# A change to a kernel

A Trainium2 kernel in raw Bass. Each change is traced through the code before it is run; then its result is given, and at the end why.

## The inputs

The reference program's inputs, by name, type and shape:

~~~text
x: float32 [3125, 256]
src: int32 [53125]
dst: int32 [53125]
L0_gnn_ln1_w: float32 [256]
L0_gnn_ln1_b: float32 [256]
L0_gnn_ln2_w: float32 [256]
L0_gnn_ln2_b: float32 [256]
L0_gnn_wq: float32 [256, 256]
L0_gnn_bq: float32 [256]
L0_gnn_wk: float32 [256, 256]
L0_gnn_bk: float32 [256]
L0_gnn_wv: float32 [256, 256]
L0_gnn_bv: float32 [256]
L0_gnn_wskip: float32 [256, 256]
L0_gnn_bskip: float32 [256]
L0_gnn_w1: float32 [256, 512]
L0_gnn_b1: float32 [512]
L0_gnn_w2: float32 [512, 256]
L0_gnn_b2: float32 [256]
L0_ffn_Wr: float32 [256, 8]
L0_ffn_br: float32 [8]
L0_ffn_W1: float32 [8, 256, 512]
L0_ffn_b1: float32 [8, 512]
L0_ffn_W2: float32 [8, 512, 256]
L0_ffn_b2: float32 [8, 256]
L0_ffn_gamma: float32 [256]
L0_ffn_beta: float32 [256]
L1_gnn_W1: float32 [256, 256]
L1_gnn_b1: float32 [256]
L1_gnn_W2: float32 [256, 256]
L1_gnn_b2: float32 [256]
L1_gnn_a: float32 [1]
L1_ffn_Wr: float32 [256, 8]
L1_ffn_br: float32 [8]
L1_ffn_ln_g: float32 [8, 256]
L1_ffn_ln_b: float32 [8, 256]
L1_ffn_W1: float32 [8, 256, 1024]
L1_ffn_b1: float32 [8, 1024]
L1_ffn_W2: float32 [8, 1024, 256]
L1_ffn_b2: float32 [8, 256]
~~~

## The kernel

This version passes the check below. Parts that the changes do not touch are left out, as marked.

~~~python
from contextlib import ExitStack
import math
import concourse.bass as bass
from concourse import mybir
F32 = mybir.dt.float32
F16 = mybir.dt.float16
BF16 = mybir.dt.bfloat16
I32 = mybir.dt.int32
ALU = mybir.AluOpType
ACT = mybir.ActivationFunctionType
AX = mybir.AxisListType.X
P = 128
N = 3125
D = 256
KD = D // P
E = 53125
HEADS = 4
C = D // HEADS
NT = (N + P - 1) // P
TAIL = N - (NT - 1) * P
EC = (E + P - 1) // P
RING = 8
ET = ((E + NT * (P - 1)) // P + RING) // RING * RING
EXPERTS = 8
EPS = 1e-5
FAR = 1e30
GT = 5
# ... lines 28 to 33 stand in the diff
def flat(ap):
    return ap.rearrange("p o d -> p (o d)")
class Scope:
    def __init__(self, nc, ctx, tag):
        self.nc, self.ctx, self.tag = nc, ctx, tag
        self.sems = []
        ctx.callback(self.end)
    def end(self):
        if self.sems:
            self.nc.clear_and_free_semaphores(self.sems)
            self.nc.all_engine_barrier()
    def sb(self, name, shape, dt=F32):
        return self.ctx.enter_context(self.nc.sbuf_tensor(f"{name}_{self.tag}", shape, dt))
    def ps(self, name, shape, dt=F32):
        return self.ctx.enter_context(self.nc.psum_tensor(f"{name}_{self.tag}", shape, dt))
    def sem(self, name):
        self.sems.append(self.nc.alloc_semaphore(f"{name}_{self.tag}"))
        return self.sems[-1]
def chained(dve, sem):
    step = [0]
    def then(ins):
        step[0] += 1
        ins.then_inc(sem, 1)
        dve.wait_ge(sem, step[0])
    return then
def row(dram, n=D):
    return dram.rearrange("(o d) -> o d", o=1).to_broadcast([P, n])
def constants(nc, sc):
    c = {"iota_t": sc.sb("iota_t", [P, ET], F16), "iota_l": sc.sb("iota_l", [P, P], F16),
         "iota_lf": sc.sb("iota_lf", [P, P]), "iota_b": sc.sb("iota_b", [P, NT]), "iota_tf": sc.sb("iota_tf", [1, ETX]),
         "iota_e": sc.sb("iota_e", [P, EXPERTS]), "below": sc.sb("below", [P, P]), "ones": sc.sb("ones", [P, P]),
         "real": sc.sb("real", [P, P]), "ident": sc.sb("ident", [P, P]), "ident_b": sc.sb("ident_b", [P, P], BF16),
         "ones_b": sc.sb("ones_b", [P, P], BF16)}
    with ExitStack() as inner:
        filled = Scope(nc, inner, "const").sem("filled")
        block = inner.enter_context(nc.Block())
        @block.gpsimd
        def _(pool):
            for name, n in (("iota_t", ET), ("iota_l", P), ("iota_lf", P), ("iota_b", NT), ("iota_tf", ETX)):
# ... lines 73 to 82 left out
            for name, ones in (("ident", "ones"), ("ident_b", "ones_b")):
# ... lines 84 to 86 left out
def load_nodes(nc, x, X):
    with ExitStack() as ctx:
        sc = Scope(nc, ctx, "load")
        cleared, loaded = sc.sem("cleared"), sc.sem("loaded")
        block = ctx.enter_context(nc.Block())
        @block.vector
        def _(dve):
            nc.vector.memset(X[:, NT - 1, :], 0.0).then_inc(cleared, 1)
        @block.sync
        def _(sp):
            sp.dma_start(X[:, 0:NT - 1, :], x[0:(NT - 1) * P, :].rearrange("(b p) d -> p b d", p=P)).then_inc(loaded, 16)
            sp.wait_ge(cleared, 1)
            sp.dma_start(X[0:TAIL, NT - 1, :], x[(NT - 1) * P:N, :]).then_inc(loaded, 16)
            sp.wait_ge(loaded, 32)
def store_nodes(nc, X, out):
    with ExitStack() as ctx:
        stored = Scope(nc, ctx, "store").sem("stored")
# ... lines 104 to 109 left out
def sort_edges(nc, tag, key, other, consts, local_of, other_of, bucket_of):
    with ExitStack() as ctx:
        sc = Scope(nc, ctx, tag)
# ... lines 113 to 124 left out
        first = sc.sb("first", [P, NT])
# ... lines 126 to 135 left out
        begun = running[0:1, :, :].rearrange("p b j -> p (b j)")[:, 0:NT * (ETX // 2)].rearrange("p (t b) -> p t b", b=NT)
        ps = [sc.ps(f"sorted{k}", [P, 512]) for k in range(3)]
        ps_before = sc.ps("before", [P, NT])
        ps_total = sc.ps("total", [P, NT])
        loaded, padded, chain = sc.sem("loaded"), sc.sem("padded"), sc.sem("chain")
        counted, summed = sc.sem("counted"), sc.sem("summed")
        onehots, onehots_used = sc.sem("onehots"), sc.sem("onehots_used")
        full = E // EC
        block = ctx.enter_context(nc.Block())
        @block.sync
        def _(sp):
            sp.wait_ge(padded, 2)
            for dram, tile in ((key, key_i), (other, oth_i)):
                sp.dma_start(tile[0:full, :], dram[0:full * EC].rearrange("(p j) -> p j", j=EC)).then_inc(loaded, 16)
                sp.dma_start(tile[full:full + 1, 0:E - full * EC],
                             dram[full * EC:E].rearrange("(p j) -> p j", p=1)).then_inc(loaded, 16)
        @block.vector
        def _(dve):
# ... lines 154 to 178 left out
            nc.vector.tensor_tensor(count[:, 1:NT], upto[:, 1:NT], upto[:, 0:NT - 1], ALU.subtract).then_inc(counted, 1)
# ... lines 180 to 204 left out
            nc.vector.sem_inc(onehots_used, 2)
            with dve.Fori(0, EC // 2) as i:
                for u in range(2):
                    j = i * 2 + u
                    dve.wait_ge(onehots_used, j + 1)
                    nc.vector.tensor_scalar(in_tile[:, u, :], consts["iota_t"][:, :], tile_f[:, at(j)], None,
                                            ALU.is_equal).then_inc(onehots, 1)
                    for k in range(3):
                        nc.vector.tensor_scalar(in_lane[:, u, k, :], consts["iota_l"][:, :], lane_f[:, at(j)],
                                                pay[:, k, at(j)], ALU.is_equal, ALU.mult).then_inc(onehots, 1)
# ... lines 215 to 220 left out
        def _(pe):
            pe.wait_ge(counted, 1)
            nc.tensor.matmul(ps_before[:, :], consts["below"][:, :], count[:, :], start=True, stop=True)
            nc.tensor.matmul(ps_total[:, :], consts["ones"][:, :], count[:, :], start=True, stop=True).then_inc(summed, 1)
            for k in range(3):
                nc.tensor.matmul(ps[k][:, 0:ET], zl[:, :], zr[:, :], start=True, stop=False, skip_group_check=True)
            with pe.Fori(0, EC // 2) as i:
                for u in range(2):
                    pe.wait_ge(onehots, i * 8 + (4 * u + 4))
                    for k in range(3):
                        mm = nc.tensor.matmul(ps[k][:, 0:ET], in_lane[:, u, k, :], in_tile[:, u, :],
                                              start=False, stop=False, skip_group_check=True)
                    mm.then_inc(onehots_used, 1)
def layer_norm(nc, tag, src, dst, gamma=None, beta=None, add_to=None):
    with ExitStack() as ctx:
        sc = Scope(nc, ctx, tag)
# ... lines 237 to 242 left out
        loaded, chain, deviated = sc.sem("loaded"), sc.sem("chain"), sc.sem("deviated")
        stats_done, aggregated, scaled = sc.sem("stats_done"), sc.sem("aggregated"), sc.sem("scaled")
# ... lines 245 to 251 left out
        def _(act):
            act.wait_ge(aggregated, NT + 1)
            nc.scalar.activation(rstd[:, :], moments[:, :, 1], ACT.Sqrt, bias=eps[:, 0:1]).then_inc(deviated, 1)
        @block.vector
        def _(dve):
            nc.vector.memset(eps[:, :], EPS).then_inc(aggregated, 1)
            with dve.Fori(0, NT) as t:
                nc.vector.bn_stats(flat(stats[:, at(t), :]), flat(src[:, at(t), :])).then_inc(stats_done, 1)
# ... lines 260 to 265 left out
            with dve.Fori(0, NT) as t:
                nc.vector.tensor_scalar(flat(dst[:, at(t), :]), flat(src[:, at(t), :]),
                                        flat(moments[:, at(t), 0:1]), rstd[:, at(t)],
                                        ALU.subtract, ALU.mult).then_inc(scaled, 1)
# ... lines 270 to 281 left out
def small_phase(nc, tag, row_dram, work):
    with ExitStack() as ctx:
        sc = Scope(nc, ctx, tag)
        r = sc.sb("r", [P, D])
        loaded, chain = sc.sem("loaded"), sc.sem("chain")
# ... lines 287 to 299 left out
def project(nc, tag, consts, source, weights, bias_rows, width, steps, handle, stores):
    with ExitStack() as ctx:
        sc = Scope(nc, ctx, tag)
        placed = sc.sb("placed", [P, 2, D])
        turned = sc.sb("turned", [P, 2, D])
        W = sc.sb("W", [P, KD, width])
        biases = sc.sb("biases", [P, width])
        ps_turn = [sc.ps(f"turn{u}", [P, D]) for u in range(2)]
        out = [sc.ps(f"out{u}", [P, max(width, 512) if width > 256 else width]) for u in range(2)]
        loaded, stored = sc.sem("loaded"), sc.sem("stored")
        pool_placed, pe_turned, act_turned = sc.sem("pool_placed"), sc.sem("pe_turned"), sc.sem("act_turned")
        pe_projected, dve_handled = sc.sem("pe_projected"), sc.sem("dve_handled")
# ... lines 312 to 324 left out
        def _(pool):
            def body(t0, n):
                for u in range(n):
                    pool.wait_ge(pe_turned, t0 * 2 + (u + 1) * 2)
                    nc.gpsimd.tensor_copy(placed[:, u, :], flat(source[:, at(t0 + u), :])).then_inc(pool_placed, 1)
            in_pairs(pool, body)
        @block.tensor
        def _(pe):
            nc.tensor.sem_inc(pe_turned, 4)
            nc.tensor.sem_inc(pe_projected, 2)
            pe.wait_ge(loaded, 16 * (len(weights) + len(bias_rows)))
            def body(t0, n):
                for u in range(n):
                    pe.wait_ge(pool_placed, t0 + (u + 1))
                    pe.wait_ge(act_turned, t0 + (u + 1))
                    for k in range(KD):
                        nc.tensor.transpose(ps_turn[u][:, k * P:(k + 1) * P], placed[:, u, k * P:(k + 1) * P],
                                            consts["ident"][:, :]).then_inc(pe_turned, 1)
                for u in range(n):
                    pe.wait_ge(act_turned, t0 + (u + 3))
                    pe.wait_ge(dve_handled, t0 * steps + (u + 1) * steps)
                    for c0 in range(0, width, 512):
                        w = min(512, width - c0)
                        for k in range(KD):
                            mm = nc.tensor.matmul(out[u][:, c0:c0 + w], turned[:, u, k * P:(k + 1) * P],
                                                  W[:, k, c0:c0 + w], start=(k == 0), stop=(k == KD - 1))
                    mm.then_inc(pe_projected, 1)
            in_pairs(pe, body)
        @block.scalar
        def _(act):
            nc.scalar.sem_inc(act_turned, 2)
            def body(t0, n):
                for u in range(n):
                    act.wait_ge(pe_turned, t0 * 2 + (u + 3) * 2)
                    act.wait_ge(pe_projected, t0 + (u + 1))
                    nc.scalar.activation(turned[:, u, :], ps_turn[u][:, :], ACT.Copy).then_inc(act_turned, 1)
            in_pairs(act, body)
        @block.vector
        def _(dve):
            nc.vector.sem_inc(dve_handled, 2 * steps)
# ... lines 365 to 375 left out
def turn_nodes(nc, tag, consts, source, dest):
    with ExitStack() as ctx:
        sc = Scope(nc, ctx, tag)
        placed = sc.sb("placed", [P, 2, D])
        ps_turn = [sc.ps(f"turn{u}", [P, D]) for u in range(2)]
        pool_placed, pe_turned, act_turned = sc.sem("pool_placed"), sc.sem("pe_turned"), sc.sem("act_turned")
        block = ctx.enter_context(nc.Block())
        @block.gpsimd
        def _(pool):
            def body(t0, n):
                for u in range(n):
                    pool.wait_ge(pe_turned, t0 * 2 + (u + 1) * 2)
                    nc.gpsimd.tensor_copy(placed[:, u, :], flat(source[:, at(t0 + u), :])).then_inc(pool_placed, 1)
            in_pairs(pool, body)
        @block.tensor
        def _(pe):
            nc.tensor.sem_inc(pe_turned, 4)
            def body(t0, n):
                for u in range(n):
                    pe.wait_ge(pool_placed, t0 + (u + 1))
                    pe.wait_ge(act_turned, t0 + (u + 1))
                    for k in range(KD):
                        nc.tensor.transpose(ps_turn[u][:, k * P:(k + 1) * P], placed[:, u, k * P:(k + 1) * P],
                                            consts["ident"][:, :]).then_inc(pe_turned, 1)
            in_pairs(pe, body)
        @block.scalar
        def _(act):
            nc.scalar.sem_inc(act_turned, 2)
            def body(t0, n):
                for u in range(n):
                    act.wait_ge(pe_turned, t0 * 2 + (u + 3) * 2)
                    nc.scalar.activation(dest[:, :, at((t0 + u) * P, P)], ps_turn[u][:, :].rearrange("p (k n) -> p k n", k=KD),
                                         ACT.Copy).then_inc(act_turned, 1)
# ... lines 409 to 415 stand in the diff
    return [eng.alloc_register(f"{name}{n}") for n in range(BATCH)]
def load_buckets(eng, regs, bucket_of, start):
    eng.load(regs, bucket_of[0:1, at(start, BATCH)])
    return [eng.snap(r, min_val=0, max_val=NT - 1) for r in regs]
def done(eng, sem, i, s, lag=0):
    eng.wait_ge(sem, i * STEPS + (s + 1 + AHEAD - lag))
# ... lines 422 to 433 stand in the diff
                            local_of[:, at(t, n), None].to_broadcast(shape), ALU.is_equal).then_inc(made, 1)
def attention_scores(nc, consts, k_table, Q3, edges, scores, most):
    local_of, other_of, bucket_of = edges
    with ExitStack() as ctx:
        sc = Scope(nc, ctx, "score")
# ... lines 439 to 450 stand in the diff
        gathered = [sc.sem(f"gathered{r}") for r in range(RING)]
        indexed, begun, cleared = sc.sem("indexed"), sc.sem("begun"), sc.sem("cleared")
        dve_onehot, pe_turned, act_turned, act_away = (sc.sem(s) for s in ("dve_onehot", "pe_turned", "act_turned", "act_away"))
        pe_q, dve_product, dve_score, act_kept = (sc.sem(s) for s in ("pe_q", "dve_product", "dve_score", "act_kept"))
        dve_upper, dve_halves, pe_all, dve_most, dve_merged = (sc.sem(s) for s in (
            "dve_upper", "dve_halves", "pe_all", "dve_most", "dve_merged"))
        block = ctx.enter_context(nc.Block())
        @block.gpsimd
        def _(pool):
            gather_rows(nc, pool, k_table, rows, index, indexed, begun, gathered)
        @block.scalar
# ... lines 462 to 489 stand in the diff
                nc.tensor.sem_inc(s, AHEAD)
            def turn(i, s):
                u = s % 2
                done(pe, dve_onehot, i, s)
                done(pe, act_away, i, s, 2)
                for g in range(STEP):
                    tr = nc.tensor.transpose(ps_turn[u][:, g * P:(g + 1) * P], onehot[:, u, g, :], consts["ident"][:, :])
                tr.then_inc(pe_turned, 1)
            regs = bucket_registers(pe, "pe_score")
            def take_q(i, s, buckets):
                u = s % 2
                done(pe, act_turned, i, s)
                done(pe, dve_product, i, s, 2)
# ... lines 503 to 509 stand in the diff
            def spread(i, s):
                u = s % 2
                done(pe, act_away, i, s)
                done(pe, dve_halves, i, s)
# ... lines 514 to 520 stand in the diff
                            c = g * HEADS + h
                            mm = nc.tensor.matmul(ps_all[u][:, g, h * P:(h + 1) * P],
# ... lines 523 to 537 stand in the diff
                nc.vector.sem_inc(s, AHEAD)
            nc.vector.memset(most[:, :, :], -FAR).then_inc(cleared, 1)
            dve.wait_ge(cleared, 1)
            def onehots(i, s):
# ... lines 542 to 608 stand in the diff
            gather_rows(nc, pool, v_table, rows, index, indexed, begun, gathered)
        @block.scalar
# ... lines 611 to 709 stand in the diff
        sc = Scope(nc, ctx, tag)
        rows = sc.sb("rows", [P, RING, D + 1])
        index = sc.sb("index", [P, RING], I32)
        onehot = sc.sb("onehot", [P, 2, STEP, P])
# ... lines 714 to 733 stand in the diff
            pe.wait_ge(cleared, 2)
            with pe.Fori(0, ET // RING) as i:
# ... lines 736 to 742 stand in the diff
                        mm = nc.tensor.matmul(ps_sum[u][g][:, 0:D + 1], onehot[:, u, g, :], rows[:, r, :], start=True, stop=True)
                    mm.then_inc(pe_summed, 1)
# ... lines 745 to 751 stand in the diff
            def onehots(i, s):
                done(dve, pe_summed, i, s, 2)
                make_onehot(nc, consts, onehot[:, s % 2, :, :], local_of, i * RING + s * STEP, STEP, dve_onehot)
            regs = bucket_registers(dve, f"dve_{tag}")
            onehots(0, 0)
            with dve.Fori(0, ET // RING) as i:
# ... lines 758 to 764 stand in the diff
        none = sc.sb("none", [P, NT, HEADS])
        chain = sc.sem("chain")
        block = ctx.enter_context(nc.Block())
        @block.vector
        def _(dve):
            then = chained(dve, chain)
            den = total[:, :, D:AW]
            then(nc.vector.tensor_scalar(none[:, :, :], den, 0.0, None, ALU.is_equal))
            then(nc.vector.tensor_tensor(none[:, :, :], none[:, :, :], den, ALU.add))
            then(nc.vector.reciprocal(none[:, :, :], none[:, :, :]))
            for h in range(HEADS):
                part = total[:, :, h * C:(h + 1) * C]
                then(nc.vector.tensor_tensor(part, part, none[:, :, h:h + 1].to_broadcast([P, NT, C]), ALU.mult))
            then(nc.vector.tensor_tensor(skip[:, :, :], skip[:, :, :], total[:, :, 0:D], ALU.add))
            then(nc.vector.tensor_tensor(X[:, :, :], X[:, :, :], skip[:, :, :], ALU.add))
def divide_by_count(nc, tag, total, table=None, bias=None, slope=None, residual=None, dest=None, add_to=None):
    with ExitStack() as ctx:
        sc = Scope(nc, ctx, tag)
        inv = sc.sb("inv", [P, NT])
        some = sc.sb("some", [P, NT])
        b_row = sc.sb("b_row", [P, D])
        a = sc.sb("a", [P, 1])
        low = sc.sb("low", [P, NT, D]) if dest is not None or add_to is not None else None
        loaded, chain, divided, stored = sc.sem("loaded"), sc.sem("chain"), sc.sem("divided"), sc.sem("stored")
        block = ctx.enter_context(nc.Block())
        @block.sync
        def _(sp):
            if table is not None:
                sp.wait_ge(divided, 1)
                sp.dma_start(table.rearrange("(b p) d -> p b d", p=P), total[:, :, 0:D]).then_inc(stored, 16)
                sp.wait_ge(stored, 16)
            else:
                sp.dma_start(b_row[:, :], row(bias)).then_inc(loaded, 16)
                sp.dma_start(a[:, :], row(slope, 1)).then_inc(loaded, 16)
        @block.vector
        def _(dve):
            then = chained(dve, chain)
            count = total[:, :, D]
# ... lines 803 to 805 left out
            then(nc.vector.tensor_tensor(inv[:, :], inv[:, :], some[:, :], ALU.mult))
            body = total[:, :, 0:D]
            then(nc.vector.tensor_tensor(body, body, inv[:, :, None].to_broadcast([P, NT, D]), ALU.mult))
            if table is not None:
                nc.vector.sem_inc(divided, 1)
                return
            dve.wait_ge(loaded, 32)
            then(nc.vector.tensor_tensor(body, body, b_row[:, None, :].to_broadcast([P, NT, D]), ALU.add))
            if residual is not None:
                then(nc.vector.tensor_tensor(body, body, residual[:, :, :], ALU.add))
            then(nc.vector.tensor_scalar(low[:, :, :], body, 0.0, a[:, 0:1], ALU.min, ALU.mult))
            if dest is not None:
                then(nc.vector.scalar_tensor_tensor(out=dest[:, :, :], in0=body, scalar=0.0, in1=low[:, :, :],
                                                    op0=ALU.max, op1=ALU.add))
            else:
                then(nc.vector.scalar_tensor_tensor(out=body, in0=body, scalar=0.0, in1=low[:, :, :],
                                                    op0=ALU.max, op1=ALU.add))
                then(nc.vector.tensor_tensor(add_to[:, :, :], add_to[:, :, :], body, ALU.add))
def top_two(nc, sc, then, consts, probs, T):
    found = []
    left = probs
    for n in range(2):
        best = sc[f"best{n}"]
        first = sc[f"first{n}"]
        one = sc[f"one{n}"]
        wide = [P, T, EXPERTS]
        names = consts["iota_e"][:, None, :].to_broadcast(wide)
# ... lines 833 to 850 left out
def softmax_steps(nc, dve, then, peak, sums, x, T, exp_asked, exp_done, n):
    shape = [P, T, x.shape[2]]
    then(nc.vector.tensor_reduce(peak[:, :], x[:, :, :], AX, ALU.max))
    nc.vector.tensor_tensor(x[:, :, :], x[:, :, :], peak[:, :, None].to_broadcast(shape), ALU.subtract).then_inc(exp_asked, 1)
# ... lines 855 to 858 left out
def route_all(nc, consts, U, Wr, br, chosen, gate):
    capacity = float(math.ceil(N * 1.25 / EXPERTS))
    with ExitStack() as ctx:
        sc = Scope(nc, ctx, "route")
# ... lines 863 to 872 left out
        total = sc.ps("total", [P, D])
        loaded, chain, summed = sc.sem("loaded"), sc.sem("chain"), sc.sem("summed")
        exp_asked, exp_done = sc.sem("exp_asked"), sc.sem("exp_done")
# ... lines 876 to 881 left out
        def _(pe):
            nc.tensor.matmul(total[:, :], consts["real"][:, :], U[:, NT - 1, :], start=True, stop=False)
            for t in range(NT - 1):
                mm = nc.tensor.matmul(total[:, :], consts["ones"][:, :], U[:, t, :], start=False, stop=(t == NT - 2))
            mm.then_inc(summed, 1)
        @block.scalar
        def _(act):
            for n, x in enumerate((rw, rw, two)):
                act.wait_ge(exp_asked, n + 1)
                nc.scalar.activation(x[:, :, :], x[:, :, :], ACT.Exp).then_inc(exp_done, 1)
# ... lines 892 to 913 left out
def route_each(nc, consts, logits, br, gate):
    with ExitStack() as ctx:
        sc = Scope(nc, ctx, "each")
# ... lines 917 to 919 left out
        loaded, chain, exp_asked, exp_done = sc.sem("loaded"), sc.sem("chain"), sc.sem("exp_asked"), sc.sem("exp_done")
# ... lines 921 to 926 left out
        def _(act):
            act.wait_ge(exp_asked, 1)
            nc.scalar.activation(logits[:, :, :], logits[:, :, :], ACT.Exp).then_inc(exp_done, 1)
# ... lines 930 to 942 left out
def feed_forward(nc, tag, uT, acc, F, experts, params, gate, chosen=None, affine=None):
# ... lines 944 to 947 left out
    with ExitStack() as ctx:
        sc = Scope(nc, ctx, tag)
# ... lines 950 to 967 left out
        def each(eng, body, before=None, after=None):
# ... lines 969 to 1022 left out
        def _(pe):
# ... lines 1024 to 1027 left out
            def body(s, e, g, step):
                pe.wait_ge(pool_x, step * xs + xs)
                for j in range(J):
                    pe.wait_ge(act_h, step * J + (j + 1))
                    for a in range(2):
                        for k in range(KD):
                            mm = nc.tensor.matmul(ps_h[j % 2][:, a, 0:half], w1[s][:, k, j * P:(j + 1) * P],
# ... lines 1035 to 1037 left out
                for v in range(GT):
                    pe.wait_ge(dve_part, step * GT + (v + 1 if v == 0 else v))
                    for j in range(J):
                        mm = nc.tensor.matmul(ps_y[v % 2][:, :], hid[:, j, v * P:(v + 1) * P], w2[s][:, j, :],
# ... lines 1042 to 1045 left out
        def _(act):
# ... lines 1047 to 1050 left out
            def body(s, e, g, step):
                for j in range(J):
                    act.wait_ge(pe_h, step * J + (j + 3))
                    nc.scalar.activation(hid[:, j, :].rearrange("p (a n) -> p a n", a=2), ps_h[j % 2][:, :, 0:half], ACT.Gelu,
                                         bias=b1c[s][:, j:j + 1]).then_inc(act_h, 1)
            each(act, body, before)
        @block.vector
        def _(dve):
# ... lines 1059 to 1064 left out
            def body(s, e, g, step):
                for v in range(GT):
# ... lines 1067 to 1070 left out
                    cur = flat(acc[:, at(g * GT + v), :])
# ... lines 1072 to 1077 left out
def program(nc, x, src, dst, ln1_w, ln1_b, ln2_w, ln2_b, wq, bq, wk, bk, wv, bv, wskip, bskip, w1, b1, w2, b2,
# ... lines 1079 to 1081 left out
    with ExitStack() as ctx:
# ... lines 1083 to 1090 left out
        X = keep.sb("X", [P, NT, D])
        U = keep.sb("U", [P, NT, D])
        load_nodes(nc, x, X)
        layer_norm(nc, "ln_x0", X, U)
        with ExitStack() as part:
            loc = Scope(nc, part, "att")
            Q3 = loc.sb("Q3", [P, NT, 3 * D], BF16)
            with ExitStack() as inner:
                kv = Scope(nc, inner, "kv")
                H, K, V = kv.sb("H", [P, NT, D]), kv.sb("K", [P, NT, D]), kv.sb("V", [P, NT, D])
                layer_norm(nc, "ln_1", U, H, ln1_w, ln1_b)
                q, rest = kv.sb("q", [P, 2, D]), kv.sb("rest", [P, 2, D])
                def handle(u, t, ps, biases, then, settle):
# ... lines 1104 to 1107 left out
                    cur = flat(U[:, at(t), :])
# ... lines 1109 to 1123 left out
            scores = loc.sb("scores", [P, ETX, HEADS])
            most = loc.sb("most", [P, NT, HEADS])
# ... lines 1126 to 1131 left out
            total = loc.sb("total", [P, NT, AW])
# ... lines 1133 to 1151 left out
        with ExitStack() as part:
            loc = Scope(nc, part, "hyper")
            H, total = loc.sb("H", [P, NT, D]), loc.sb("total", [P, NT, AW])
# ... lines 1155 to 1203 left out
~~~

## The check

Each version is built for the chip and then run in the instruction-level simulator with its race detector on. The run must end, and the outputs must be finite and agree with the reference within bounds. A version can fail by a data race, a semaphore race, a deadlock, NaN or inf, wrong values, a read of memory that it has not written, or a refusal by the build. The simulator fills memory that was never written with NaN and refuses most reads of bytes that still belong to an earlier tile.

## Change 1, to the kernel above

~~~diff
--- before.py
+++ after.py
@@ -28,6 +28,7 @@
 GROUPS = NT // GT
 GW = GT * P
 ETX = ET + RING
+BANK = 512
 AW = D + HEADS
 def at(i, n=1):
     return bass.ds(i, n)
@@ -409,7 +410,9 @@
             in_pairs(act, body)
 STEP = 2
 STEPS = RING // STEP
-AHEAD = 2
+AHEAD = 4
+EARLY = 3
+SLOTS = 4
 LEAD = 4
 BATCH = 12
 def bucket_registers(eng, name):
@@ -422,12 +425,13 @@
 def gather_rows(nc, pool, table, rows, index, indexed, begun, gathered):
     with pool.Fori(0, ET // RING) as i:
         for r in range(RING):
-            pool.wait_ge(indexed, i * RING + (r + 1))
-            nc.gpsimd.sem_inc(begun, 1)
+            if r % STEP == 0:
+                pool.wait_ge(indexed, i * STEPS + (r // STEP + 1))
+                nc.gpsimd.sem_inc(begun, 1)
             pool.indirect_dma_start(rows[:, r, 0:D], None, table,
                                     bass.IndirectOffsetOnAxis(ap=index[:, r:r + 1], axis=0)).then_inc(gathered[r], 16)
-def copy_index(nc, act, index, other_of, t, r, indexed):
-    nc.scalar.activation(index[:, r:r + 1], other_of[:, at(t)], ACT.Copy).then_inc(indexed, 1)
+def copy_index(nc, index, other_of, t, s, indexed):
+    nc.scalar.activation(index[:, s * STEP:(s + 1) * STEP], other_of[:, at(t, STEP)], ACT.Copy).then_inc(indexed, 1)
 def make_onehot(nc, consts, onehot, local_of, t, n, made):
     shape = [P, n, P]
     nc.vector.tensor_tensor(onehot, consts["iota_lf"][:, None, :].to_broadcast(shape),
@@ -439,12 +443,12 @@
         rows = sc.sb("rows", [P, RING, D])
         index = sc.sb("index", [P, RING], I32)
         onehot = sc.sb("onehot", [P, 2, STEP, P])
-        turned = sc.sb("turned", [P, 2, STEP, P], BF16)
-        away = sc.sb("away", [P, 2, STEP, P], BF16)
+        turned = sc.sb("turned", [P, SLOTS, STEP, P], BF16)
+        away = sc.sb("away", [P, SLOTS, STEP, P], BF16)
         product = sc.sb("product", [P, STEP, D])
         score = sc.sb("score", [P, 2, STEP, HEADS])
         halves = sc.sb("halves", [P, 2, 2, STEP * HEADS], BF16)
-        tile_most = sc.sb("tile_most", [P, STEP, HEADS])
+        tile_most = sc.sb("tile_most", [P, 2, STEP, HEADS])
         ps_turn = [sc.ps(f"turn{u}", [P, STEP * P]) for u in range(2)]
         ps_q = [sc.ps(f"q{u}", [P, STEP * D]) for u in range(2)]
         ps_all = [sc.ps(f"all{u}", [P, STEP, HEADS * P]) for u in range(2)]
@@ -462,28 +466,27 @@
         def _(act):
             for s in (act_turned, act_away, act_kept):
                 nc.scalar.sem_inc(s, AHEAD)
-            for r in range(RING):
-                copy_index(nc, act, index, other_of, r, r, indexed)
+            for s in range(STEPS):
+                copy_index(nc, index, other_of, s * STEP, s, indexed)
             def turn(i, s):
-                u = s % 2
+                u, v = s % 2, s % SLOTS
                 done(act, pe_turned, i, s)
-                done(act, pe_q, i, s, 2)
-                nc.scalar.activation(turned[:, u, :, :].rearrange("p g e -> p (g e)"), ps_turn[u][:, :],
+                done(act, pe_q, i, s, SLOTS)
+                nc.scalar.activation(turned[:, v, :, :].rearrange("p g e -> p (g e)"), ps_turn[u][:, :],
                                      ACT.Copy).then_inc(act_turned, 1)
-                done(act, pe_all, i, s, 2)
-                nc.scalar.activation(away[:, u, :, :].rearrange("p g e -> p (g e)"), ps_turn[u][:, :], ACT.Copy, bias=-FAR,
+                done(act, pe_all, i, s, SLOTS)
+                nc.scalar.activation(away[:, v, :, :].rearrange("p g e -> p (g e)"), ps_turn[u][:, :], ACT.Copy, bias=-FAR,
                                      scale=FAR).then_inc(act_away, 1)
-            turn(0, 0)
-            turn(0, 1)
+            for s in range(EARLY):
+                turn(0, s)
             with act.Fori(0, ET // RING) as i:
                 for s in range(STEPS):
                     done(act, dve_product, i, s)
-                    for g in range(STEP):
-                        copy_index(nc, act, index, other_of, i * RING + (s * STEP + g + RING), s * STEP + g, indexed)
+                    copy_index(nc, index, other_of, i * RING + (s * STEP + RING), s, indexed)
                     done(act, dve_score, i, s)
                     nc.scalar.activation(scores[:, at(i * RING + s * STEP, STEP), :], score[:, s % 2, :, :],
                                          ACT.Copy).then_inc(act_kept, 1)
-                    turn(i, s + 2)
+                    turn(i, s + EARLY)
         @block.tensor
         def _(pe):
             for s in (pe_turned, pe_q, pe_all):
@@ -503,7 +506,7 @@
                 for g in range(STEP):
                     b = buckets[s * STEP + g]
                     for part in range(3):
-                        mm = nc.tensor.matmul(ps_q[u][:, g * D:(g + 1) * D], turned[:, u, g, :],
+                        mm = nc.tensor.matmul(ps_q[u][:, g * D:(g + 1) * D], turned[:, s % SLOTS, g, :],
                                               Q3[:, at(b), part * D:(part + 1) * D].rearrange("p o d -> p (o d)"),
                                               start=(part == 0), stop=(part == 2))
                 mm.then_inc(pe_q, 1)
@@ -514,7 +517,7 @@
                 done(pe, dve_most, i, s, 2)
                 for g in range(STEP):
                     nc.tensor.matmul(ps_all[u][:, g, :].rearrange("p (h e) -> p h e", h=HEADS), consts["ident_b"][:, :],
-                                     away[:, u, g, None, :].to_broadcast([P, HEADS, P]), start=True, stop=False,
+                                     away[:, s % SLOTS, g, None, :].to_broadcast([P, HEADS, P]), start=True, stop=False,
                                      skip_group_check=True)
                     for h in range(HEADS):
                         for part in range(2):
@@ -523,15 +526,15 @@
                                                   halves[:, u, part, c:c + 1].to_broadcast([P, P]), consts["ident_b"][:, :],
                                                   start=False, stop=(h == HEADS - 1 and part == 1), skip_group_check=True)
                 mm.then_inc(pe_all, 1)
-            turn(0, 0)
-            turn(0, 1)
+            for s in range(EARLY):
+                turn(0, s)
             take_q(0, 0, load_buckets(pe, regs, bucket_of, LEAD))
             with pe.Fori(0, ET // RING) as i:
                 buckets = load_buckets(pe, regs, bucket_of, i * RING + LEAD)
                 for s in range(STEPS):
                     take_q(i, s + 1, buckets)
                     spread(i, s)
-                    turn(i, s + 2)
+                    turn(i, s + EARLY)
         @block.vector
         def _(dve):
             for s in (dve_onehot, dve_product, dve_score, dve_upper, dve_halves, dve_most):
@@ -542,67 +545,83 @@
                 done(dve, pe_turned, i, s, 2)
                 make_onehot(nc, consts, onehot[:, s % 2, :, :], local_of, i * RING + s * STEP, STEP, dve_onehot)
             def multiply(i, s):
-                u = s % 2
                 done(dve, pe_q, i, s)
                 for g in range(STEP):
                     dve.wait_ge(gathered[s * STEP + g], i * 16 + 16)
                 done(dve, dve_score, i, s, 1)
-                nc.vector.tensor_tensor(product[:, :, :].rearrange("p g d -> p (g d)"), ps_q[u][:, :],
+                nc.vector.tensor_tensor(product[:, :, :].rearrange("p g d -> p (g d)"), ps_q[s % 2][:, :],
                                         rows[:, s * STEP:(s + 1) * STEP, :].rearrange("p g d -> p (g d)"),
                                         ALU.mult).then_inc(dve_product, 1)
+            def sum_up(i, s):
                 done(dve, dve_product, i, s)
                 done(dve, act_kept, i, s, 2)
-                nc.vector.tensor_reduce(score[:, u, :, :], product[:, :, :].rearrange("p g (h c) -> p g h c", h=HEADS), AX,
-                                        ALU.add).then_inc(dve_score, 1)
+                nc.vector.tensor_reduce(score[:, s % 2, :, :], product[:, :, :].rearrange("p g (h c) -> p g h c", h=HEADS),
+                                        AX, ALU.add).then_inc(dve_score, 1)
+            def upper_half(i, s):
                 done(dve, dve_score, i, s)
                 done(dve, pe_all, i, s, 2)
-                full = score[:, u, :, :].rearrange("p g h -> p (g h)")
-                nc.vector.tensor_copy(halves[:, u, 0, :], full).then_inc(dve_upper, 1)
+                nc.vector.tensor_copy(halves[:, s % 2, 0, :],
+                                      score[:, s % 2, :, :].rearrange("p g h -> p (g h)")).then_inc(dve_upper, 1)
+            def lower_half(i, s):
                 done(dve, dve_upper, i, s)
-                nc.vector.tensor_tensor(halves[:, u, 1, :], full, halves[:, u, 0, :], ALU.subtract).then_inc(dve_halves, 1)
-            regs = bucket_registers(dve, "dve_score")
-            def find_most(i, s, buckets):
+                nc.vector.tensor_tensor(halves[:, s % 2, 1, :], score[:, s % 2, :, :].rearrange("p g h -> p (g h)"),
+                                        halves[:, s % 2, 0, :], ALU.subtract).then_inc(dve_halves, 1)
+            def find_most(i, s):
                 u = s % 2
                 done(dve, pe_all, i, s)
-                nc.vector.tensor_reduce(tile_most[:, :, :], ps_all[u][:, :, :].rearrange("p g (h e) -> p g h e", h=HEADS),
+                nc.vector.tensor_reduce(tile_most[:, u, :, :], ps_all[u][:, :, :].rearrange("p g (h e) -> p g h e", h=HEADS),
                                         AX, ALU.max).then_inc(dve_most, 1)
-                done(dve, dve_most, i, s)
-                for g in range(STEP):
-                    b = buckets[LEAD + s * STEP + g]
-                    cur = flat(most[:, at(b), :])
-                    nc.vector.tensor_tensor(cur, cur, tile_most[:, g, :], ALU.max).then_inc(dve_merged, 1)
-                    dve.wait_ge(dve_merged, i * RING + (s * STEP + g + 1))
+            def merge(i, s, g, buckets):
+                if g == 0:
+                    done(dve, dve_most, i, s)
+                cur = flat(most[:, at(buckets[LEAD + s * STEP + g]), :])
+                dve.wait_ge(dve_merged, i * RING + (s * STEP + g + RING))
+                nc.vector.tensor_tensor(cur, cur, tile_most[:, s % 2, g, :], ALU.max).then_inc(dve_merged, 1)
+            regs = bucket_registers(dve, "dve_score")
             def round_of(i, first=False):
                 buckets = load_buckets(dve, regs, bucket_of, i * RING)
                 for s in range(STEPS):
+                    merging = s > 1 or not first
                     multiply(i, s)
+                    if merging:
+                        merge(i, s - 2, 0, buckets)
+                    sum_up(i, s)
+                    if merging:
+                        merge(i, s - 2, 1, buckets)
+                    upper_half(i, s)
+                    onehots(i, s + EARLY)
+                    lower_half(i, s)
                     if s > 0 or not first:
-                        find_most(i, s - 1, buckets)
-                    onehots(i, s + 2)
-            onehots(0, 0)
-            onehots(0, 1)
+                        find_most(i, s - 1)
+            nc.vector.sem_inc(dve_merged, RING)
+            for s in range(EARLY):
+                onehots(0, s)
             round_of(0, first=True)
             with dve.Fori(1, ET // RING) as i:
                 round_of(i)
-            find_most(ET // RING - 1, STEPS - 1, load_buckets(dve, regs, bucket_of, ET - RING))
+            last = ET // RING - 1
+            buckets = load_buckets(dve, regs, bucket_of, last * RING)
+            find_most(last, STEPS - 1)
+            for s in (STEPS - 2, STEPS - 1):
+                for g in range(STEP):
+                    merge(last, s, g, buckets)
 def attend(nc, consts, v_table, edges, total, scores, most2):
     local_of, other_of, bucket_of = edges
     with ExitStack() as ctx:
         sc = Scope(nc, ctx, "attend")
         rows = sc.sb("rows", [P, RING, D])
         index = sc.sb("index", [P, RING], I32)
-        onehot = sc.sb("onehot", [P, 2, STEP, P])
+        onehot = sc.sb("onehot", [P, SLOTS, STEP, P])
         turned = sc.sb("turned", [P, 2, STEP, P], BF16)
         less = sc.sb("less", [P, 2, STEP, HEADS])
         message = sc.sb("message", [P, 2, STEP, AW])
-        ps_turn = [sc.ps(f"turn{u}", [P, STEP * P]) for u in range(2)]
-        ps_most = sc.ps("most", [P, 2, STEP, HEADS])
-        ps_sum = [[sc.ps(f"sum{u}{g}", [P, AW]) for g in range(STEP)] for u in range(2)]
+        ps_turn = [sc.ps(f"turn{u}", [P, BANK]) for u in range(2)]
+        ps_most = [sc.ps(f"most{u}", [P, BANK]) for u in range(2)]
+        ps_sum = [[sc.ps(f"sum{u}{g}", [P, BANK]) for g in range(STEP)] for u in range(2)]
         gathered = [sc.sem(f"gathered{r}") for r in range(RING)]
         indexed, begun, cleared, each_added = sc.sem("indexed"), sc.sem("begun"), sc.sem("cleared"), sc.sem("each_added")
         dve_onehot, pe_turned, act_turned, pe_most = (sc.sem(s) for s in ("dve_onehot", "pe_turned", "act_turned", "pe_most"))
-        dve_less, act_exp, dve_message, pe_summed, dve_added = (sc.sem(s) for s in (
-            "dve_less", "act_exp", "dve_message", "pe_summed", "dve_added"))
+        dve_less, act_exp, dve_message, pe_summed = (sc.sem(s) for s in ("dve_less", "act_exp", "dve_message", "pe_summed"))
         block = ctx.enter_context(nc.Block())
         @block.gpsimd
         def _(pool):
@@ -611,99 +630,125 @@
         def _(act):
             for s in (act_turned, act_exp):
                 nc.scalar.sem_inc(s, AHEAD)
-            for r in range(RING):
-                copy_index(nc, act, index, other_of, r, r, indexed)
+            for s in range(STEPS):
+                copy_index(nc, index, other_of, s * STEP, s, indexed)
             def turn(i, s):
                 u = s % 2
                 done(act, pe_turned, i, s)
                 done(act, pe_most, i, s, 2)
-                nc.scalar.activation(turned[:, u, :, :].rearrange("p g e -> p (g e)"), ps_turn[u][:, :],
+                nc.scalar.activation(turned[:, u, :, :].rearrange("p g e -> p (g e)"), ps_turn[u][:, 0:STEP * P],
                                      ACT.Copy).then_inc(act_turned, 1)
+            def exponential(i, s):
+                u = s % 2
+                done(act, dve_less, i, s)
+                done(act, pe_summed, i, s, 2)
+                nc.scalar.activation(message[:, u, :, D:AW], less[:, u, :, :], ACT.Exp).then_inc(act_exp, 1)
             turn(0, 0)
+            turn(0, 1)
+            exponential(0, 0)
             with act.Fori(0, ET // RING) as i:
                 for s in range(STEPS):
-                    u = s % 2
-                    done(act, dve_less, i, s)
-                    done(act, pe_summed, i, s, 2)
-                    nc.scalar.activation(message[:, u, :, D:AW], less[:, u, :, :], ACT.Exp).then_inc(act_exp, 1)
-                    turn(i, s + 1)
+                    exponential(i, s + 1)
+                    turn(i, s + 2)
                     done(act, dve_message, i, s)
-                    for g in range(STEP):
-                        copy_index(nc, act, index, other_of, i * RING + (s * STEP + g + RING), s * STEP + g, indexed)
+                    copy_index(nc, index, other_of, i * RING + (s * STEP + RING), s, indexed)
         @block.tensor
         def _(pe):
             for s in (pe_turned, pe_most, pe_summed):
                 nc.tensor.sem_inc(s, AHEAD)
             regs = bucket_registers(pe, "pe_attend")
-            def turn(i, s, buckets):
+            def turn(i, s):
                 u = s % 2
                 done(pe, dve_onehot, i, s)
                 done(pe, act_turned, i, s, 2)
                 for g in range(STEP):
-                    tr = nc.tensor.transpose(ps_turn[u][:, g * P:(g + 1) * P], onehot[:, u, g, :], consts["ident"][:, :])
+                    tr = nc.tensor.transpose(ps_turn[u][:, g * P:(g + 1) * P], onehot[:, s % SLOTS, g, :],
+                                             consts["ident"][:, :])
                 tr.then_inc(pe_turned, 1)
+            def take_most(i, s, buckets):
+                u = s % 2
                 done(pe, act_turned, i, s)
                 done(pe, dve_less, i, s, 2)
                 for g in range(STEP):
                     b = buckets[s * STEP + g]
                     for part in range(2):
-                        mm = nc.tensor.matmul(ps_most[:, u, g, :], turned[:, u, g, :],
+                        mm = nc.tensor.matmul(ps_most[u][:, g * HEADS:(g + 1) * HEADS], turned[:, u, g, :],
                                               most2[:, at(b), part * HEADS:(part + 1) * HEADS].rearrange("p o d -> p (o d)"),
                                               start=(part == 0), stop=(part == 1))
                 mm.then_inc(pe_most, 1)
-            turn(0, 0, load_buckets(pe, regs, bucket_of, LEAD))
+            def sum_up(i, s):
+                u = s % 2
+                done(pe, dve_message, i, s)
+                pe.wait_ge(each_added, i * RING + ((s - 1) * STEP + AHEAD * STEP))
+                for g in range(STEP):
+                    mm = nc.tensor.matmul(ps_sum[u][g][:, 0:AW], onehot[:, s % SLOTS, g, :], message[:, u, g, :], start=True,
+                                          stop=True)
+                mm.then_inc(pe_summed, 1)
+            for s in range(EARLY):
+                turn(0, s)
+            buckets = load_buckets(pe, regs, bucket_of, LEAD)
+            take_most(0, 0, buckets)
+            take_most(0, 1, buckets)
             with pe.Fori(0, ET // RING) as i:
                 buckets = load_buckets(pe, regs, bucket_of, i * RING + LEAD)
                 for s in range(STEPS):
-                    u = s % 2
-                    turn(i, s + 1, buckets)
-                    done(pe, dve_message, i, s)
-                    done(pe, dve_added, i, s, 2)
-                    for g in range(STEP):
-                        mm = nc.tensor.matmul(ps_sum[u][g][:, :], onehot[:, u, g, :], message[:, u, g, :], start=True, stop=True)
-                    mm.then_inc(pe_summed, 1)
+                    sum_up(i, s)
+                    take_most(i, s + 2, buckets)
+                    turn(i, s + EARLY)
         @block.vector
         def _(dve):
-            for s in (dve_onehot, dve_less, dve_message, dve_added):
+            for s in (dve_onehot, dve_less, dve_message):
                 nc.vector.sem_inc(s, AHEAD)
+            nc.vector.sem_inc(each_added, AHEAD * STEP)
             nc.vector.memset(total[:, :, :], 0.0).then_inc(cleared, 1)
             dve.wait_ge(cleared, 1)
             def onehots(i, s):
-                done(dve, pe_summed, i, s, 2)
-                make_onehot(nc, consts, onehot[:, s % 2, :, :], local_of, i * RING + s * STEP, STEP, dve_onehot)
+                done(dve, pe_summed, i, s, SLOTS)
+                make_onehot(nc, consts, onehot[:, s % SLOTS, :, :], local_of, i * RING + s * STEP, STEP, dve_onehot)
+            def subtract_most(i, s):
+                u = s % 2
+                done(dve, pe_most, i, s)
+                done(dve, act_exp, i, s, 2)
+                nc.vector.tensor_tensor(less[:, u, :, :], scores[:, at(i * RING + s * STEP, STEP), :],
+                                        ps_most[u][:, 0:STEP * HEADS].rearrange("p (g h) -> p g h", g=STEP),
+                                        ALU.subtract).then_inc(dve_less, 1)
+            def weigh(i, s):
+                u = s % 2
+                done(dve, act_exp, i, s)
+                for g in range(STEP):
+                    dve.wait_ge(gathered[s * STEP + g], i * 16 + 16)
+                nc.vector.tensor_tensor(message[:, u, :, 0:D].rearrange("p g (h c) -> p g h c", h=HEADS),
+                                        rows[:, s * STEP:(s + 1) * STEP, :].rearrange("p g (h c) -> p g h c", h=HEADS),
+                                        message[:, u, :, D:AW, None].to_broadcast([P, STEP, HEADS, C]),
+                                        ALU.mult).then_inc(dve_message, 1)
             regs = bucket_registers(dve, "dve_attend")
             def round_of(i, first=False):
                 buckets = load_buckets(dve, regs, bucket_of, i * RING)
                 for s in range(STEPS):
-                    u = s % 2
-                    done(dve, pe_most, i, s)
-                    done(dve, act_exp, i, s, 2)
-                    nc.vector.tensor_tensor(less[:, u, :, :], scores[:, at(i * RING + s * STEP, STEP), :], ps_most[:, u, :, :],
-                                            ALU.subtract).then_inc(dve_less, 1)
-                    if s > 0 or not first:
-                        add_sums(nc, dve, total, ps_sum[(s - 1) % 2], buckets, i, s - 1, AW, pe_summed, dve_added, each_added)
-                    onehots(i, s + 1)
-                    done(dve, act_exp, i, s)
-                    for g in range(STEP):
-                        dve.wait_ge(gathered[s * STEP + g], i * 16 + 16)
-                    nc.vector.tensor_tensor(message[:, u, :, 0:D].rearrange("p g (h c) -> p g h c", h=HEADS),
-                                            rows[:, s * STEP:(s + 1) * STEP, :].rearrange("p g (h c) -> p g h c", h=HEADS),
-                                            message[:, u, :, D:AW, None].to_broadcast([P, STEP, HEADS, C]),
-                                            ALU.mult).then_inc(dve_message, 1)
-            onehots(0, 0)
+                    adding = s > 0 or not first
+                    weigh(i, s)
+                    subtract_most(i, s + 1)
+                    if adding:
+                        add_sum(nc, dve, total, ps_sum[(s - 1) % 2], buckets, i, s - 1, 0, AW, pe_summed, each_added)
+                    onehots(i, s + EARLY)
+                    if adding:
+                        add_sum(nc, dve, total, ps_sum[(s - 1) % 2], buckets, i, s - 1, 1, AW, pe_summed, each_added)
+            for s in range(EARLY):
+                onehots(0, s)
+            subtract_most(0, 0)
             round_of(0, first=True)
             with dve.Fori(1, ET // RING) as i:
                 round_of(i)
-            add_sums(nc, dve, total, ps_sum[(STEPS - 1) % 2], load_buckets(dve, regs, bucket_of, ET - RING), ET // RING - 1, STEPS - 1, AW, pe_summed, dve_added, each_added)
-def add_sums(nc, dve, total, ps, buckets, i, s, width, pe_summed, dve_added, each_added):
-    for g in range(STEP):
-        b = buckets[LEAD + s * STEP + g]
-        if g == 0:
-            done(dve, pe_summed, i, s)
-        cur = flat(total[:, at(b), 0:width])
-        nc.vector.tensor_tensor(cur, cur, ps[g][:, 0:width], ALU.add).then_inc(each_added, 1)
-        dve.wait_ge(each_added, i * RING + (s * STEP + g + 1))
-    nc.vector.sem_inc(dve_added, 1)
+            buckets = load_buckets(dve, regs, bucket_of, ET - RING)
+            for g in range(STEP):
+                add_sum(nc, dve, total, ps_sum[(STEPS - 1) % 2], buckets, ET // RING - 1, STEPS - 1, g, AW, pe_summed,
+                        each_added)
+def add_sum(nc, dve, total, ps, buckets, i, s, g, width, pe_summed, each_added):
+    if g == 0:
+        done(dve, pe_summed, i, s)
+    cur = flat(total[:, at(buckets[LEAD + s * STEP + g]), 0:width])
+    dve.wait_ge(each_added, i * RING + (s * STEP + g + AHEAD * STEP))
+    nc.vector.tensor_tensor(cur, cur, ps[g][:, 0:width], ALU.add).then_inc(each_added, 1)
 def edge_sums(nc, tag, consts, table, edges, total):
     local_of, other_of, bucket_of = edges
     with ExitStack() as ctx:
@@ -714,20 +759,19 @@
         ps_sum = [[sc.ps(f"sum{u}{g}", [P, 512]) for g in range(STEP)] for u in range(2)]
         gathered = [sc.sem(f"gathered{r}") for r in range(RING)]
         indexed, begun, cleared, each_added = sc.sem("indexed"), sc.sem("begun"), sc.sem("cleared"), sc.sem("each_added")
-        dve_onehot, pe_summed, dve_added = (sc.sem(s) for s in ("dve_onehot", "pe_summed", "dve_added"))
+        dve_onehot, pe_summed = sc.sem("dve_onehot"), sc.sem("pe_summed")
         block = ctx.enter_context(nc.Block())
         @block.gpsimd
         def _(pool):
             gather_rows(nc, pool, table, rows, index, indexed, begun, gathered)
         @block.scalar
         def _(act):
-            for r in range(RING):
-                copy_index(nc, act, index, other_of, r, r, indexed)
+            for s in range(STEPS):
+                copy_index(nc, index, other_of, s * STEP, s, indexed)
             with act.Fori(0, ET // RING) as i:
                 for s in range(STEPS):
                     done(act, pe_summed, i, s)
-                    for g in range(STEP):
-                        copy_index(nc, act, index, other_of, i * RING + (s * STEP + g + RING), s * STEP + g, indexed)
+                    copy_index(nc, index, other_of, i * RING + (s * STEP + RING), s, indexed)
         @block.tensor
         def _(pe):
             nc.tensor.sem_inc(pe_summed, AHEAD)
@@ -736,7 +780,7 @@
                 for s in range(STEPS):
                     u = s % 2
                     done(pe, dve_onehot, i, s)
-                    done(pe, dve_added, i, s, 2)
+                    pe.wait_ge(each_added, i * RING + ((s - 1) * STEP + AHEAD * STEP))
                     for g in range(STEP):
                         r = s * STEP + g
                         pe.wait_ge(gathered[r], i * 16 + 16)
@@ -745,7 +789,7 @@
         @block.vector
         def _(dve):
             nc.vector.sem_inc(dve_onehot, AHEAD)
-            nc.vector.sem_inc(dve_added, AHEAD)
+            nc.vector.sem_inc(each_added, AHEAD * STEP)
             nc.vector.memset(total[:, :, :], 0.0).then_inc(cleared, 1)
             nc.vector.memset(rows[:, :, D:D + 1], 1.0).then_inc(cleared, 1)
             dve.wait_ge(cleared, 2)
@@ -758,7 +802,8 @@
                 buckets = load_buckets(dve, regs, bucket_of, i * RING)
                 for s in range(STEPS):
                     onehots(i, s + 1)
-                    add_sums(nc, dve, total, ps_sum[s % 2], buckets, i, s, D + 1, pe_summed, dve_added, each_added)
+                    for g in range(STEP):
+                        add_sum(nc, dve, total, ps_sum[s % 2], buckets, i, s, g, D + 1, pe_summed, each_added)
 def join_attention(nc, total, skip, X):
     with ExitStack() as ctx:
         sc = Scope(nc, ctx, "join")
~~~

### Trace

1. Hunks in order.
 - BANK = 512 is new. AHEAD goes from 2 to 4; EARLY = 3 and SLOTS = 4 are new.
 - `gather_rows` and `copy_index`: one `indexed` count per pair instead of per row.
 - Scores buffers: `turned` and `away` get 4 slots, `tile_most` gets 2.
 - Scores, ACT and PE: look-ahead of 3 steps, slot `s % SLOTS`.
 - Scores, DVE: the work is split into `multiply`, `sum_up`, `upper_half`, `lower_half`, `find_most` and a later `merge`.
 - Attend: `onehot` gets 4 slots, all PSUM tensors become [P, 512], `dve_added` goes, and the ACT, PE and DVE programs are reordered.
 - `add_sum` handles one tile per call. `edge_sums` waits on `each_added`.

2. Sizes. 53125 + 25·127 = 56300; 56300 // 128 = 439; (439 + 8) // 8 · 8 gives ET = 440 and ETX = 448. The loops make 55 trips of 4 steps, n = 0..219.

3. `done` waits for `i * STEPS + (s + 1 + AHEAD - lag)`. Each producer starts with 4, so lag L asks for step n−L to be complete. At n = 0 with lag 4 the value is 1, already met. Every printed semaphore that `done` reads is pre-incremented by AHEAD in its phase, `pe_summed` and `dve_onehot` of `edge_sums` included.

4. Gather. Can Pool read `index[:, r:r+1]` for odd r without a wait? One activation writes both columns before its increment, and the wait at r = 0, 2, 4, 6 is `i * STEPS + (r // STEP + 1)`: 1..4 on trip 0, 109..112 on trip 27, 217..220 on trip 54. ACT refills pair s only after `dve_product`, `dve_message` or `pe_summed` of that step, and each of those producers first waited for both `gathered` semaphores. The index read and the row read are therefore over. The last refill reads columns 446..447, inside 448.

5. Scores, slots. ACT writes `turned[v]` after `pe_q` of n−4 and `away[v]` after `pe_all` of n−4; PE reads both at `s % SLOTS`, and 4 steps per trip keep the slots aligned. `onehot` still has 2 slots: `onehots(n+3)` overwrites that of n+1 and waits for `pe_turned` of n+1. `ps_turn[u]` is rewritten after `act_away` of n−2, the second of its two ACT readers. The Trainium skill calls the ScalarE queue strict FIFO. From n = 3 on, `take_q(n-2)` on PE has also waited for `act_turned` of that step.

6. Scores, cycle test. DVE trip n needs `pe_q` n, which needs `act_turned` n (ACT trip n−3) and `dve_product` n−2. `onehots(n+3)` needs PE `turn(n+1)`, of trip n−2. `find_most(n-1)` needs `spread(n-1)`, which needs `lower_half(n-1)` of the previous DVE trip. PE `turn(n+3)` needs `onehots(n+3)`, which DVE issues before `find_most(n-1)`. In the prologue, `onehots(0, 2)` needs `pe_turned` 0, which needs only the first onehot. No cycle forms.

7. Does `find_most` overwrite `tile_most` too early? On trip n it writes the slot of n−3. Before that, `merge(n-2, 0)` waits for `dve_merged` of 8 plus all earlier merges. After the loop `find_most(219)` writes the slot that `merge(217, 1)` read. It waits for `pe_all` 219, which follows `dve_halves` 219, issued after `dve_upper` 219 was waited for. That upper copy stands behind `merge(217, 1)` in the FIFO VectorE queue, and a completion semaphore of a later in-order instruction carries the order.

8. `merge` counts. The initial 8 serves the first merge (wait 8); the last merge, number 439, waits for 447 = 8 + 439. Bucket positions: `LEAD + (s-2)*STEP + g` runs 0..7, and 8..11 after the loop. Other buffers: `product` is rewritten after `dve_score` n−1; `score` and `halves` after `act_kept` n−2 and `pe_all` n−2, where `find_most(n-2)` already covered the `score` reads of the halves.

9. Attend, PSUM. 2 + 2 + 4 tensors of 2 KiB fill exactly 8 banks. No printed enclosing scope holds PSUM. Each u has its own bank, so PE writing one `ps_most` does not meet DVE reading the other.

10. Attend, buffers. `onehots(n+3)` replaces slot n−1 after `pe_summed` n−1. `turned` waits for `pe_most` n−2, `ps_most` for `dve_less` n−2, `less` for `act_exp` n−2. `message` 0:D is written after `act_exp` n, which itself waited for `pe_summed` n−2. PE's `each_added` value at n is 8 + 2(n−1): exactly the additions through n−2, hence the release of `ps_sum[u]`.

11. Attend, cycle test. `weigh(n)` needs `exponential(n)` (ACT trip n−1), then `subtract_most(n)` (DVE trip n−1), then `take_most(n)` (PE trip n−2), then ACT `turn(n)` of trip n−2, then PE `turn(n)` of trip n−3. No edge goes forward, and the chain ends three trips back. The tail balances: ACT trip 219 asks for `dve_less` 220, which `subtract_most(54, 4)` gives. Bucket index for `take_most(i, 5)` is 10..11 of 12.

12. What does the new tail read? `subtract_most(54, 4)` reads `scores[:, at(440, 2), :]`, inside ETX. The printed writer reaches only 438..439. The region follows the freed `H`, `K`, `V`, so bytes there were probably written by a former tensor and are finite. The result goes to `less[0]`, then through `exponential(54, 4)` to `message[0, :, D:AW]`, after `pe_summed` of 218. No later `weigh` or `sum_up` takes it, so no output depends on it. Lines 1126 to 1131, 1133 to 1151 and 1155 on are left out, so another writer of the tail cannot be excluded or shown. This stays an open risk of a refused read.

13. Scores `onehots(54, 6)` reads `local_of` 444..445, two columns further than before; the fill of that tail is in left-out lines, and the array has to reach there for the older read of 442..443 as well.

14. `edge_sums`. `onehots(n+1)` waits for `pe_summed` n−1; `add_sum` takes positions 4..11; PE waits for the additions of n−2. It closes like step 10.

15. Forecast: orders, counts, slots and banks close throughout. The riskiest access is the look-ahead read of `scores` at 440..441. Its value dies in `message` slot 0, but a refusal of stale bytes could fail the run, and the printed lines do not settle that. A pass is slightly more likely, with such a refused read the main alternative.

Verdict before the run: it passes the check (chance of passing: 57 in 100).

### Result

The version read memory that it had not written, or went out of bounds.

~~~text
RuntimeError: Attempt to read data for sbuf tensor scores_att (id: 95) accessed memory that's potentially conflicting with
  - H_kv (line 47, 
~~~

## Trying a fix

Step 12 found this fault: `scores_att` is the tile whose columns 440..441 `subtract_most(54, 4)` reads, and `H_kv` is the earlier owner of those bytes. The message is cut after "line 47,". The repair can write the tail before `attend`; `attention_scores`, which fills the other columns, suits.

~~~diff
--- before.py
+++ after.py
@@ -541,5 +541,6 @@
                 nc.vector.sem_inc(s, AHEAD)
             nc.vector.memset(most[:, :, :], -FAR).then_inc(cleared, 1)
-            dve.wait_ge(cleared, 1)
+            nc.vector.memset(scores[:, ET:ETX, :], 0.0).then_inc(cleared, 1)
+            dve.wait_ge(cleared, 2)
             def onehots(i, s):
                 done(dve, pe_turned, i, s, 2)
~~~

The memset writes columns 440..447, disjoint from ACT's 0..439, and the wait for 2 counts both memsets before the phase ends. The look-ahead then reads zeros, and its exponential reaches no sum. No space is added. The remaining risk is a fault that the refusal hid, such as an order in `attend` that only the full run tests. Chance of passing: 83 in 100.

The patched version passed the check.

The run confirms that the look-ahead read was what failed and that writing the tail removes it; the patched version was not run on a chip. This is a cure: the bytes that `subtract_most(54, 4)` reads now hold zeros written under that tensor's name. It keeps the reordering and adds one memset in the scores phase. The look-ahead read itself stays, and by the code its value reached no output before the patch either. The doubt about `local_of` at 444..445 brought no refusal in this run.

## Why change 1 failed

The deciding rule is in the stated check: most reads of bytes that still belong to an earlier tile are refused, whether or not the value is used. Before the change, the subtraction took step s itself, so the read ended at columns 438..439, which ACT had written.

By the code only the checker objects, since step 220 enters no output. A chip was not run.

The trace in hindsight. Step 12 reached the right read and both ranges, then weighed the wrong point with "bytes there were probably written by a former tensor and are finite", though it rightly kept a refused read as an open risk. Under the stated check a former tensor's bytes are here themselves the refusal, finite or not. It had even named the former owners `H`, `K`, `V`.

Step 15 rightly took a refusal of stale bytes as the main alternative, but still called a pass slightly more likely. A dead result does not excuse the read. The allocation `scores = loc.sb("scores", [P, ETX, HEADS])` after the `kv` scope, the single printed writer, and `subtract_most(i, s + 1)` at i = 54, s = 3 made the refusal the likelier end before the run. The allowance for an unseen writer should not have outweighed the printed one.

The older read of 442..443 that step 13 names does not show that `local_of` is filled at 444..445. The patched run, which makes those reads and was not refused, answers that doubt.

To carry over. When a software-pipelining change moves a read one step ahead, evaluate its index on the last trip and find who wrote those columns under that tensor's name. In this check, most reads of bytes left by a freed tensor are refused even if the value is never used.
